# A change to a kernel

A Trainium2 kernel in Tile for eight cores. Each change is traced through the code before it is run; then its result is given, and at the end why.

## The inputs

From the reference program:

~~~python
kernel_name = 'mk_audio_tower_d1_tok_audfeat768_r4_790319'
~~~

The reference program's inputs, by name, type and shape, before any split over the cores:

~~~text
x: bfloat16 [64, 125, 192]
L0_tok_W_w: bfloat16 [192, 192]
L0_tok_W_b: bfloat16 [192]
L0_tok_b: bfloat16 [192]
L0_tok_V_w: bfloat16 [1, 192]
L0_tok_V_b: bfloat16 [1]
L0_tok_P_w: bfloat16 [192, 192]
L0_tok_P_b: bfloat16 [192]
L0_attn_w_q: bfloat16 [8, 192, 96]
L0_attn_w_k: bfloat16 [8, 192, 96]
L0_attn_w_v: bfloat16 [8, 192, 96]
L0_attn_w_o: bfloat16 [8, 96, 192]
L0_attn_rel_emb: bfloat16 [8, 199, 96, 1]
L0_ffn_gate_weight: bfloat16 [8, 192]
L0_ffn_gate_bias: bfloat16 [8]
L0_ffn_w1: bfloat16 [8, 128, 192]
L0_ffn_w2: bfloat16 [8, 192, 128]
L0_ffn_w3: bfloat16 [8, 128, 192]
L0_ffn_sw1: bfloat16 [128, 192]
L0_ffn_sw2: bfloat16 [192, 128]
L0_ffn_sw3: bfloat16 [128, 192]
~~~

## The kernel

This version passes the check below.

~~~python
import concourse.bass as bass
from concourse import mybir
from contextlib import ExitStack
BF = mybir.dt.bfloat16
F32 = mybir.dt.float32
HF = mybir.dt.float16
A = mybir.ActivationFunctionType
OP = mybir.AluOpType
X = mybir.AxisListType.X
NB = 8
S = 125
D = 192
H = 8
DH = 96
NP = 61
E = 8
T = NB * NP
HT = T // 2
SCALE = DH ** -0.5
AXES = ("core_a", "core_b", "hbm")
def input_shard_spec():
    spec = {"x": (AXES, None, None)}
    for n in ("L0_attn_w_q", "L0_attn_w_k", "L0_attn_w_v", "L0_attn_w_o", "L0_ffn_w1", "L0_ffn_w2", "L0_ffn_w3"):
        spec[n] = (AXES, None, None)
    return spec
def kernel(tc, ins, outs):
    nc = tc.nc
    V, S_, G, PE = nc.vector, nc.scalar, nc.gpsimd, nc.tensor
    group = [list(range(8))]
    ET = mybir.EngineType
    with ExitStack() as ctx:
        cst = ctx.enter_context(tc.tile_pool(name="cst", bufs=1))
        wrk = ctx.enter_context(tc.tile_pool(name="wrk", bufs=2))
        psp = ctx.enter_context(tc.tile_pool(name="psp", bufs=7, space=bass.MemoryType.PSUM))
        psa = ctx.enter_context(tc.tile_pool(name="psa", bufs=1, space=bass.MemoryType.PSUM))
        drm = ctx.enter_context(tc.tile_pool(name="drm", bufs=1, space=bass.MemoryType.DRAM))
        ctx.enter_context(tc.manual_schedule(engines={ET.PE, ET.Activation, ET.DVE, ET.Pool}))
        def mm():
            return psp.tile([128, 512], F32, name="mm")
        def tp(dt=BF):
            return psp.tile([128, 1024], dt, name="tp", tag="mm")
        def sb(shape, dt, name):
            return cst.tile(shape, dt, name=name)
        xr = sb([125, 2, 4, D], BF, "xr")
        xs = ins["x"].rearrange("b s d -> (b s) d").rearrange("(hf r j) d -> hf r j d", hf=2, j=4)
        wW = sb([96, 2, D], BF, "wW")
        rows = sb([16, D], BF, "rows")
        w3_ = sb([96, 3, 2, DH], BF, "w3_")
        wo = sb([96, D], BF, "wo")
        wP = sb([96, 2, D], BF, "wP")
        w13 = sb([128, 2, 2, D], BF, "w13")
        w2 = sb([96, 2, 2, 128], BF, "w2")
        rel = sb([128, H, DH], BF, "rel")
        gb = sb([128, E], BF, "gb")
        nc.sync.dma_start(out=xr[0:112, 0], in_=xs[0, 0:112])
        nc.scalar.dma_start(out=xr[112:125, 0], in_=xs[0, 112:125])
        nc.sync.dma_start(out=xr[0:112, 1], in_=xs[1, 0:112])
        nc.sync.dma_start(out=rows[8:9, :], in_=ins["L0_tok_W_b"][None, :])
        nc.sync.dma_start(out=rows[9:10, :], in_=ins["L0_tok_b"][None, :])
        nc.sync.dma_start(out=rows[10:11, :], in_=ins["L0_tok_V_w"][:, :])
        nc.sync.dma_start(out=rows[0:8, :], in_=ins["L0_ffn_gate_weight"][:, :])
        nc.sync.dma_start(out=wP[:], in_=ins["L0_tok_P_w"].rearrange("(c p) t -> p c t", c=2))
        nc.scalar.dma_start(out=wW[:], in_=ins["L0_tok_W_w"].rearrange("(c p) t -> p c t", c=2))
        nc.scalar.dma_start(out=xr[112:125, 1], in_=xs[1, 112:125])
        for i, n in enumerate(("L0_attn_w_q", "L0_attn_w_k", "L0_attn_w_v")):
            nc.scalar.dma_start(out=w3_[:, i], in_=ins[n][0].rearrange("(c p) d -> p c d", c=2))
        nc.scalar.dma_start(out=wo[:], in_=ins["L0_attn_w_o"][0])
        nc.sync.dma_start(out=rel[:], in_=ins["L0_attn_rel_emb"][:, 36:164, :, :].rearrange("h r d o -> r h (d o)"))
        for k, (a, b, c) in enumerate((
            (ins["L0_ffn_w1"][0], ins["L0_ffn_w3"][0], ins["L0_ffn_w2"][0]),
            (ins["L0_ffn_sw1"][:, :], ins["L0_ffn_sw3"][:, :], ins["L0_ffn_sw2"][:, :]),
        )):
            nc.sync.dma_start(out=w13[:, k, 0], in_=a)
            nc.sync.dma_start(out=w13[:, k, 1], in_=b)
            nc.sync.dma_start(out=w2[:, k], in_=c.rearrange("(c p) i -> p c i", c=2))
        ident = sb([128, 128], BF, "ident")
        idh = sb([128, 128], HF, "idh")
        maskT = sb([128, S], BF, "maskT")
        mhalf = sb([128, 4], F32, "mhalf")
        xTB = sb([128, 1000], BF, "xTB")
        PTB = sb([128, D], BF, "PTB")
        WTB = sb([128, D], BF, "WTB")
        xP = sb([S, NB, 194], HF, "xP")
        xPl = sb([S, NB, D], HF, "xPl")
        V.memset(ident[:], 0.0)
        wz = sb([128, 512], BF, "wz")
        V.memset(wz[:], 0.0)
        V.memset(WTB[64:128, :], 0.0)
        V.memset(PTB[64:128, :], 0.0)
        V.memset(maskT[:], 0.0)
        V.memset(xTB[64:128, :], 0.0)
        V.memset(xTB[64:65, :], 1.0)
        V.memset(mhalf[:], -0.5)
        V.memset(xP[:, :, 192:194], 1.0)
        G.affine_select(out=ident[:], in_=ident[:], compare_op=OP.not_equal, fill=1.0, base=0,
                        pattern=[[-1, 128]], channel_multiplier=1)
        for q in (0, 64):
            m = maskT[q:q + 64, :]
            G.affine_select(out=m, in_=m, compare_op=OP.is_ge, fill=-1e30, base=0, pattern=[[1, S]], channel_multiplier=-2)
            G.affine_select(out=m, in_=m, compare_op=OP.is_ge, fill=-1e30, base=3, pattern=[[-1, S]], channel_multiplier=2)
        G.dma_start(out=PTB[64:65, :], in_=ins["L0_tok_P_b"][None, :])
        G.dma_start(out=gb[:], in_=ins["L0_ffn_gate_bias"][None, :].to_broadcast([128, E]))
        tA = sb([128, T], HF, "tA")
        tE = sb([128, T], HF, "tE")
        tO = sb([128, T], HF, "tO")
        t2A = sb([128, T], HF, "t2A")
        t2E = sb([128, T], HF, "t2E")
        t2O = sb([128, T], HF, "t2O")
        brev = sb([128, H, NP], HF, "brev")
        sel = sb([128, 128], BF, "sel")
        perm = sb([128, 2, 2, 122], HF, "perm")
        tri = sb([128, E, E], F32, "tri")
        gb2 = sb([128, E], F32, "gb2")
        Pm = [sb([128, H, 64], HF, f"Pm{i}") for i in range(4)]
        def pool_consts_a():
            G.memset(tE[64:128, :], 0.0)
            G.memset(tO[0:64, :], 0.0)
            G.memset(brev[:], 0.0)
            G.memset(sel[:], 0.0)
            for o in (0, 64):
                G.affine_select(out=sel[:, o:o + 61], in_=sel[:, o:o + 61], compare_op=OP.not_equal, fill=1.0,
                                base=-60, pattern=[[1, 61]], channel_multiplier=1)
            for q in Pm:
                G.memset(q[:, :, 61:64], 0.0)
        def pool_consts_b():
            G.memset(t2E[64:128, :], 0.0)
            G.memset(t2O[0:64, :], 0.0)
            G.memset(perm[:], 0.0)
            for i in range(2):
                v = perm[i * 64:i * 64 + 61]
                G.affine_select(out=v, in_=v, compare_op=OP.not_equal, fill=1.0, base=i * 61,
                                pattern=[[122, 2], [-1, 2], [-2, 122]], channel_multiplier=1)
            G.tensor_tensor(gb2[:], gb[:], gb[:], OP.add)
            G.memset(tri[:], 1.0)
            G.affine_select(out=tri[:], in_=tri[:], compare_op=OP.is_gt, fill=0.0, base=0,
                            pattern=[[1, E], [-1, E]], channel_multiplier=0)
        pool_consts_a()
        def fill(n):
            w = psa.tile([128, 512], F32, name="warm", tag="acc")
            for i in range(n):
                PE.matmul(w[:], wz[:, 0:128], wz[:], start=True, stop=True)
        fill(9)
        smT = sb([128, 2, 16], BF, "smT")
        WTA = sb([128, D], BF, "WTA")
        PTA = sb([128, D], BF, "PTA")
        xTA = sb([128, 1000], BF, "xTA")
        def wtrans(src, tA_, tB_):
            t = tp()
            for c in range(2):
                PE.transpose(t[:, c * 96:c * 96 + 96], src[:, c, 0:128], ident[0:96, 0:96])
            for c in range(2):
                PE.transpose(t[0:64, 192 + c * 96:288 + c * 96], src[:, c, 128:192], ident[0:96, 0:96])
            V.tensor_copy(tA_[:], t[:, 0:192])
            V.tensor_copy(tB_[0:64, :], t[0:64, 192:384])
        for hf in range(2):
            ta = tp()
            tb = tp()
            cs_ = slice(hf * 500, hf * 500 + 500)
            for j in range(4):
                PE.transpose(ta[:, j * 126:j * 126 + S], xr[:, hf, j, 0:128], ident[0:S, 0:S])
            for j in range(4):
                PE.transpose(tb[0:64, j * 126:j * 126 + S], xr[:, hf, j, 128:192], ident[0:S, 0:S])
            V.tensor_copy(xTA[:, cs_].rearrange("p (r j) -> p j r", j=4),
                          ta[:, 0:504].rearrange("p (j r) -> p j r", j=4)[:, :, 0:S])
            S_.copy(xTB[0:64, cs_].rearrange("p (r j) -> p j r", j=4),
                    tb[0:64, 0:504].rearrange("p (j r) -> p j r", j=4)[:, :, 0:S])
            if hf == 0:
                wtrans(wW, WTA, WTB)
        t = tp()
        PE.transpose(t[:, 0:11], rows[0:11, 0:128], ident[0:11, 0:11])
        PE.transpose(t[0:64, 16:27], rows[0:11, 128:192], ident[0:11, 0:11])
        PE.transpose(t[64:128, 16:27], rows[0:11, 128:192], ident[0:11, 0:11])
        V.tensor_copy(smT[:, :, 0:11], t[:, 0:32].rearrange("p (a b) -> p a b", a=2)[:, :, 0:11])
        bias = sb([128, 2], F32, "bias")
        V.tensor_tensor(bias[:], smT[:, :, 8], smT[:, :, 9], OP.add)
        ATA = sb([128, 1000], HF, "ATA")
        ATB = sb([128, 500], HF, "ATB")
        for hf in range(2):
            cs_ = slice(hf * 500, hf * 500 + 500)
            p = mm()
            PE.matmul(p[:, 0:500], WTA[:, 0:128], xTA[:, cs_], start=True, stop=False)
            PE.matmul(p[:, 0:500], WTB[:, 0:128], xTB[:, cs_], start=False, stop=True)
            S_.activation(ATA[:, cs_], p[:, 0:500], A.Tanh, bias=bias[:, 0:1])
        pB = mm()
        for w, xx, st in ((WTA, xTA, True), (WTB, xTB, False)):
            for hf in range(2):
                PE.matmul(pB[hf * 64:hf * 64 + 64, 0:500], w[:, 128:192], xx[:, hf * 500:hf * 500 + 500], start=st, stop=not st)
        S_.activation(ATB[:], pB[:, 0:500], A.Tanh, bias=bias[:, 1:2])
        vrep = sb([128, 2, 64], BF, "vrep")
        V.tensor_copy(vrep[:], smT[:, :, 10:11].to_broadcast([128, 2, 64]))
        mineA = sb([128, 576], HF, "mineA")
        mineE = sb([128, 576], BF, "mineE")
        shW = sb([128, 576], BF, "shW")
        qkv = sb([96, 3, D], BF, "qkv")
        attnW = sb([128, H, 576], HF, "attnW")
        moeW = sb([128, E, 576], BF, "moeW")
        cc1 = tc.collective(replica_groups=group, shared_outs=[attnW[:], moeW[:]], sems=2)
        cc = cc1.__enter__()
        t = tp()
        for i in range(3):
            for c in range(2):
                PE.transpose(t[0:96, i * D + c * 96:i * D + c * 96 + 96], w3_[:, i, c, :], ident[0:96, 0:96])
        V.tensor_copy(qkv[:].rearrange("p a b -> p (a b)"), t[0:96, 0:576])
        def headw():
            p = mm()
            PE.matmul(p[:, 0:192], qkv[:, 1, 0:128], qkv[:, 0, :], start=True, stop=True)
            PE.matmul(p[:, 192:384], qkv[:, 2, 0:128], wo[:], start=True, stop=True)
            p2 = mm()
            PE.matmul(p2[0:64, 0:192], qkv[:, 1, 128:192], qkv[:, 0, :], start=True, stop=True)
            PE.matmul(p2[64:128, 0:192], qkv[:, 2, 128:192], wo[:], start=True, stop=True)
            V.tensor_copy(mineA[:, 0:384], p[:, 0:384])
            V.tensor_copy(mineA[:, 384:576], p2[:, 0:192])
            i1 = cc.remote_dma_broadcast_einops(attnW[:], mineA[:], remote_sem=cc.sems[0], repeat="R p f -> S p R f")
            return i1
        def expw(k, dst, eng):
            t = tp()
            for i in range(2):
                PE.transpose(t[:, i * 128:i * 128 + 128], w13[:, k, i, 0:128], ident[:])
                PE.transpose(t[:, 384 + i * 96:480 + i * 96], w2[:, k, i, :], ident[0:96, 0:96])
            for i in range(2):
                PE.transpose(t[i * 64:i * 64 + 64, 256:384], w13[:, k, i, 128:192], ident[:])
            if eng is V:
                V.tensor_copy(dst[:], t[:, 0:576])
            else:
                S_.copy(dst[:], t[:, 0:576])
        eb = sb([S, 4, 128], HF, "eb")
        ebT = sb([128, 4, S], HF, "ebT")
        def band():
            pl = mm()
            PE.matmul(pl[:, 0:500], ident[:], maskT[:, None, :].to_broadcast([128, 4, S]), start=True, stop=False)
            for hf in range(2):
                PE.matmul(pl[hf * 64:hf * 64 + 64, 0:500], vrep[:, 0, :], ATA[:, hf * 500:hf * 500 + 500], start=False, stop=False)
            for hf in range(2):
                r = slice(hf * 64, hf * 64 + 64)
                PE.matmul(pl[r, 0:500], vrep[r, 1, :], ATB[r, :], start=False, stop=True)
            nm = wrk.tile([128, 4], F32, name="nm")
            V.tensor_reduce(nm[:], pl[:, 0:500].rearrange("p (b t) -> p b t", b=4), X, OP.max, negate=True)
            for j in range(4):
                S_.activation(ebT[:, j, :], pl[:, j * S:j * S + S], A.Exp, bias=nm[:, j:j + 1])
        def band2():
            t = tp(HF)
            for j in range(4):
                PE.transpose(t[0:S, j * 128:j * 128 + 128], ebT[:, j, :], idh[:])
            V.tensor_copy(eb[:, :, 0:64], t[0:S, 0:512].rearrange("p (j q) -> p j q", j=4)[:, :, 0:64])
            V.tensor_copy(eb[:, :, 64:128], t[0:S, 0:512].rearrange("p (j q) -> p j q", j=4)[:, :, 64:128])
        def xproj(b2):
            p = mm()
            for i in range(2):
                c = slice((b2 * 2 + i) * S, (b2 * 2 + i) * S + S)
                PE.matmul(p[0:S, i * D:(i + 1) * D], xTA[:, c], PTA[:], start=True, stop=False)
                PE.matmul(p[0:S, i * D:(i + 1) * D], xTB[:, c], PTB[:], start=False, stop=True)
            bs, pv = slice(b2 * 2, b2 * 2 + 2), p[0:S, 0:2 * D].rearrange("p (a d) -> p a d", a=2)
            S_.copy(xP[:, bs, 0:192], pv)
            los[b2] = pv
        los = {}
        def xproj_lo(b2):
            bs = slice(b2 * 2, b2 * 2 + 2)
            V.tensor_tensor(xPl[:, bs, :], los[b2], xP[:, bs, 0:192], OP.subtract)
        def stats(src, n):
            st = wrk.tile([128, 6], F32, name="st", bufs=4)
            V.bn_stats(st[0:n], src)
            return st
        def layernorm(srcs, dsts, n, sts=None):
            mv = wrk.tile([128, 2, 2], F32, name="mv")
            sts = sts or [stats(srcs[g], n) for g in range(2)]
            for g in range(2):
                V.bn_aggr(mv[0:n, g, :], sts[g][0:n])
            ve = wrk.tile([128, 2], F32, name="ve")
            V.tensor_scalar(ve[0:n], mv[0:n, :, 1], 1e-5, None, OP.add)
            rs = wrk.tile([128, 2], F32, name="rs")
            G.tensor_tensor(rs[0:n], ve[0:n], mhalf[0:n, 0:2], OP.pow)
            yield
            for g in range(2):
                V.tensor_scalar(dsts[g], srcs[g], mv[0:n, g, 0:1], rs[0:n, g:g + 1], OP.subtract, OP.mult)
        h = sb([128, 4, D], F32, "h")
        hh = sb([128, 4, D], HF, "hh")
        hl = sb([128, 4, D], HF, "hl")
        xn = sb([128, 4, D], HF, "xn")
        u = sb([128, 12, T], HF, "u")
        Y = sb([128, 12, T], HF, "Y")
        h2 = sb([122, 4, D], F32, "h2")
        x2 = sb([122, 4, D], HF, "x2")
        def run(gen):
            for _ in gen:
                pass
        def tokens(f):
            gs_ = (2 * f, 2 * f + 1)
            ps, sts = [], []
            de = wrk.tile([128, 2], F32, name="de")
            rd = wrk.tile([128, 2], F32, name="rd")
            mv = wrk.tile([128, 2, 2], F32, name="mv1")
            for g in gs_:
                p = mm()
                for i in range(2):
                    b = g * 2 + i
                    w = eb[:, b % 4, (b // 4) * 64:(b // 4) * 64 + 64]
                    PE.matmul(p[i * 64:i * 64 + 64, 0:193], w, xP[:, b, 0:193], start=True, stop=False)
                    PE.matmul(p[i * 64:i * 64 + 64, 0:192], w, xPl[:, b, :], start=False, stop=True)
                ps.append(p)
            yield
            for k in range(2):
                sts.append(stats(ps[k][:, 0:192], 128))
                V.tensor_copy(de[:, k:k + 1], ps[k][:, 192:193])
            for k in range(2):
                V.bn_aggr(mv[:, k, :], sts[k][:])
            ve = wrk.tile([128, 2], F32, name="ve1")
            V.scalar_tensor_tensor(ve[:], de[:], 1e-5, de[:], OP.mult, OP.mult)
            V.tensor_tensor(ve[:], ve[:], mv[:, :, 1], OP.add)
            rs = wrk.tile([128, 2], F32, name="rs1")
            G.tensor_tensor(rs[:], ve[:], mhalf[:, 0:2], OP.pow)
            V.reciprocal(rd[:], de[:])
            yield
            for k, g in enumerate(gs_):
                V.tensor_scalar(xn[:, g, :], ps[k][:, 0:192], mv[:, k, 0:1], rs[:, k:k + 1], OP.subtract, OP.mult)
            for k, g in enumerate(gs_):
                S_.activation(h[:, g, :], ps[k][:, 0:192], A.Identity, scale=rd[:, k:k + 1])
            ff = slice(2 * f, 2 * f + 2)
            G.tensor_copy(hh[:, ff, :], h[:, ff, :])
            G.tensor_tensor(hl[:, ff, :], h[:, ff, :], hh[:, ff, :], OP.subtract)
            yield
            t = tp(HF)
            for k in range(2):
                g = 2 * f + k
                PE.transpose(t[:, k * 128:k * 128 + 128], xn[:, g, 0:128], idh[:])
            for k in range(2):
                g = 2 * f + k
                PE.transpose(t[0:64, 256 + k * 128:384 + k * 128], xn[:, g, 128:192], idh[:])
                PE.transpose(t[64:128, 256 + k * 128:384 + k * 128], xn[:, g, 128:192], idh[:])
            fs = slice(f * HT, f * HT + HT)
            tv = t[:, 0:512].rearrange("p (c b q) -> p c b q", c=2, b=4)
            V.tensor_copy(tA[:, fs].rearrange("p (b q) -> p b q", b=4), tv[:, 0, :, 0:61])
            V.tensor_copy(tE[0:64, fs].rearrange("p (b q) -> p b q", b=4), tv[0:64, 1, :, 0:61])
            V.tensor_copy(tO[64:128, fs].rearrange("p (b q) -> p b q", b=4), tv[64:128, 1, :, 0:61])
        es = sb([128, H], F32, "es")
        esb = sb([128, H], HF, "esb")
        def posbias0(a, b):
            V.tensor_reduce(es[:, a:b], rel[:, a:b, :], X, OP.add)
            if b == H:
                V.tensor_scalar(esb[:], es[:], 1.0 / SCALE, None, OP.mult)
        def posbias1():
            t = tp(HF)
            PE.transpose(t[0:8, 0:128], esb[:], idh[:])
            est = sb([8, 128], HF, "est")
            S_.copy(est[:], t[0:8, 0:128])
            esd = drm.tile([8, 128], HF, name="esd")
            nc.sync.dma_start(out=esd[:], in_=est[:])
            base = esd[:, :]
            for i0, n in ((0, 48), (48, 13)):
                src = bass.AP(tensor=base.tensor, offset=base.offset + i0 + 3, ap=[[1, n], [128, H], [1, NP]])
                nc.sync.dma_start(out=brev[i0:i0 + n], in_=src)
        V.tensor_copy(idh[:], ident[:])
        wtrans(wP, PTA, PTB)
        posbias0(0, 4)
        band()
        inc1 = headw()
        xproj(0)
        xproj(1)
        band2()
        xproj_lo(0)
        xproj_lo(1)
        xproj(2)
        xproj(3)
        t0, t1 = tokens(0), tokens(1)
        next(t0)
        posbias0(4, 8)
        next(t0)
        fill(3)
        posbias1()
        expw(0, mineE, S_)
        expw(1, shW, S_)
        xproj_lo(2)
        next(t0)
        xproj_lo(3)
        fill(1)
        run(t0)
        next(t1)
        next(t1)
        inc2 = cc.remote_dma_broadcast_einops(moeW[:], mineE[:], remote_sem=cc.sems[1], repeat="R p f -> S p R f")
        cc.wait_inc(cc.sems[0], inc1, acquire=[attnW[:]])
        cc.wait_inc(cc.sems[1], inc2, acquire=[moeW[:]])
        cc1.__exit__(None, None, None)
        VB = sb([128, 4, D], HF, "VB")
        aw = attnW[:].rearrange("p (a two) f -> p two a f", two=2)
        nc.sync.dma_start(out=VB[0:64], in_=aw[64:128, 0, :, 384:576])
        nc.sync.dma_start(out=VB[64:128], in_=aw[64:128, 1, :, 384:576])
        def uproj(f, jj, eng):
            fs = slice(f * HT, f * HT + HT)
            p = mm()
            for k in range(2):
                j = jj * 2 + k
                o = p[:, k * HT:k * HT + HT]
                if j < 8:
                    PE.matmul(o, attnW[:, j, 0:128], tA[:, fs], start=True, stop=False)
                    PE.matmul(o, attnW[:, j, 384:512], tE[:, fs], start=False, stop=True)
                else:
                    for c, (ws, tt) in enumerate((((128, 192), tA), ((512, 576), tE))):
                        for i in range(2):
                            hd = (j - 8) * 2 + i
                            PE.matmul(p[i * 64:i * 64 + 64, k * HT:k * HT + HT], attnW[:, hd, ws[0]:ws[1]], tt[:, fs],
                                      start=(c == 0), stop=(c == 1))
            ov, iv = u[:, jj * 2:jj * 2 + 2, fs], p[:, 0:T].rearrange("p (a t) -> p a t", a=2)
            if eng is V:
                V.tensor_copy(ov, iv)
            else:
                S_.copy(ov, iv)
        def sprod(g):
            p = mm()
            pv = p[:, 0:488]
            PE.matmul(pv, sel[:], brev[:].rearrange("p h k -> p (h k)"), start=True, stop=False)
            cbs = [slice((g * 2 + i) * 61, (g * 2 + i) * 61 + 61) for i in range(2)]
            for i in range(2):
                PE.matmul(p[i * 64:i * 64 + 61, 0:488], tA[:, cbs[i]], u[:, 0:8, cbs[i]], start=False, stop=False)
            for par, tt in ((0, tE), (1, tO)):
                for i in range(2):
                    ph = p[i * 64:i * 64 + 61, 0:488].rearrange("p (a two k) -> p two a k", two=2, k=61)
                    PE.matmul(ph[:, par], tt[:, cbs[i]], u[:, 8:12, cbs[i]], start=False, stop=(par == 1))
            return p
        def softmax(g, p):
            p3 = p[:, 0:488].rearrange("p (h k) -> p h k", h=H)
            mx = wrk.tile([128, H], BF, name="mx")
            V.tensor_reduce(mx[:], p3, X, OP.max, negate=True)
            return mx
        def expo(p, mx):
            PE.matmul(p[:, 0:488], ident[:], mx[:, :, None].to_broadcast([128, H, NP]), start=False, stop=True, skip_group_check=True)
            ex = wrk.tile([128, H, NP], HF, name="ex")
            S_.activation(ex[:], p[:, 0:488].rearrange("p (h k) -> p h k", h=H), A.Exp, scale=SCALE)
            return ex
        def softmax2(g, ex):
            den = wrk.tile([128, H], F32, name="den")
            V.tensor_reduce(den[:], ex[:], X, OP.add)
            V.reciprocal(den[:], den[:])
            G.tensor_tensor(Pm[g][:, :, 0:61], ex[:], den[:, :, None].to_broadcast([128, H, NP]), OP.mult)
        PTs = {}
        def ptrans(g):
            Pg = Pm[g]
            t = tp(HF)
            for hd in range(H):
                for i in range(2):
                    r = slice(i * 64, i * 64 + 64)
                    PE.transpose(t[r, hd * 64:hd * 64 + 64], Pg[r, hd, :], idh[r, r])
            PT = wrk.tile([128, H, 64], HF, name="PT")
            V.tensor_copy(PT[:].rearrange("p h q -> p (h q)"), t[:, 0:512])
            PTs[g] = PT
        def ypart(g):
            PT = PTs[g]
            pAs, pBs = [mm() for _ in range(2)], [mm() for _ in range(2)]
            rs = [slice(i * 64, i * 64 + 64) for i in range(2)]
            cbs = [slice((g * 2 + i) * 61, (g * 2 + i) * 61 + 61) for i in range(2)]
            for i in range(2):
                PE.matmul(pAs[i][:, 0:488], xn[rs[i], g, 0:128], PT[rs[i], :, 0:61], start=True, stop=True)
            for i in range(2):
                PTv = PT[rs[i]].rearrange("p (a two) q -> p two a q", two=2)
                for par in range(2):
                    PE.matmul(pBs[i][par * 64:par * 64 + 64, 0:HT], xn[rs[i], g, 128:192], PTv[:, par, :, 0:61],
                              start=True, stop=True)
            return pAs, pBs, cbs
        def yevA(y, sides=(0, 1)):
            for i in sides:
                S_.copy(Y[:, 0:8, y[2][i]], y[0][i][:, 0:488].rearrange("p (h q) -> p h q", h=8))
        def yevB(y, sides=(0, 1)):
            for i in sides:
                V.tensor_copy(Y[:, 8:12, y[2][i]], y[1][i][:, 0:HT].rearrange("p (h q) -> p h q", h=4))
        cwbs, cwhs, h2st = {}, {}, {}
        def oproj(f):
            for tau in range(2):
                k = 2 * f + tau
                p = mm()
                o = p[0:122, 0:192]
                for gl in range(2):
                    for i, part in enumerate((hh, hl)):
                        PE.matmul(o, perm[:, gl, tau, :], part[:, 2 * f + gl, :], start=(gl + i == 0), stop=False)
                tok = slice(f * HT + tau, f * HT + HT, 2)
                for j in range(12):
                    rhs = attnW[:, j, 192:384] if j < 8 else VB[:, j - 8, :]
                    PE.matmul(o, Y[:, j, tok], rhs, start=False, stop=(j == 11))
                yield
                h2st[k] = stats(o, 122)
                S_.copy(h2[:, k, :], o)
                yield
        def norm2(f):
            yield from layernorm([h2[:, 2 * f + k, :] for k in range(2)], [x2[:, 2 * f + k, :] for k in range(2)], 122,
                                 [h2st[2 * f + k] for k in range(2)])
            yield
            fs = slice(f * HT, f * HT + HT)
            t = tp(HF)
            for k in range(2):
                g = 2 * f + k
                PE.transpose(t[:, k * 122:k * 122 + 122], x2[:, g, 0:128], idh[0:122, 0:122])
            for k in range(2):
                g = 2 * f + k
                PE.transpose(t[0:64, 256 + k * 122:378 + k * 122], x2[:, g, 128:192], idh[0:122, 0:122])
                PE.transpose(t[64:128, 256 + k * 122:378 + k * 122], x2[:, g, 128:192], idh[0:122, 0:122])
            V.tensor_copy(t2A[:, fs], t[:, 0:HT])
            V.tensor_copy(t2E[0:64, fs], t[0:64, 256:256 + HT])
            V.tensor_copy(t2O[64:128, fs], t[64:128, 256:256 + HT])
            yield
        def route(f, eng):
            pg = mm()
            for k in range(2):
                c = slice(f * HT + k * 122, f * HT + k * 122 + 122)
                PE.matmul(pg[0:122, k * 8:k * 8 + 8], t2A[:, c], smT[:, 0, 0:8], start=True, stop=False)
                PE.matmul(pg[0:122, k * 8:k * 8 + 8], t2E[:, c], smT[:, 1, 0:8], start=False, stop=True)
            cw = wrk.tile([122, 2, E + 1], F32, name="cw")
            G.memset(cw[:, :, E:E + 1], 1e-6)
            th = wrk.tile([122, 2, E], F32, name="th")
            S_.activation(th[:].rearrange("p g e -> p (g e)"), pg[0:122, 0:16], A.Tanh, scale=0.5)
            yield
            sv = wrk.tile([122, 2, E], F32, name="sv")
            V.tensor_tensor(sv[:], th[:], gb2[0:122, None, :].to_broadcast([122, 2, E]), OP.add)
            yield
            gs = wrk.tile([122, 2, 4], F32, name="gs")
            s2_ = sv[:].rearrange("p g (a two) -> p g a two", two=2)
            V.tensor_tensor(gs[:], s2_[:, :, :, 0], s2_[:, :, :, 1], OP.add)
            def pair(v, n):
                return v[:, :, None, :].to_broadcast([122, 2, n, n]), v[:, :, :, None].to_broadcast([122, 2, n, n])
            eq8 = wrk.tile([122, 2, E, E], F32, name="eq8")
            gt8 = wrk.tile([122, 2, E, E], F32, name="gt8")
            bt4 = wrk.tile([122, 2, 4, 8], F32, name="bt4")
            V.tensor_tensor(eq8[:], *pair(sv, E), OP.is_equal)
            yield
            V.tensor_tensor(bt4[:, :, :, 4:8], *pair(gs, 4), OP.is_equal)
            V.tensor_tensor(bt4[:, :, :, 0:4], *pair(gs, 4), OP.is_gt)
            yield
            V.tensor_tensor(bt4[:, :, :, 4:8], bt4[:, :, :, 4:8], tri[0:122, None, 0:4, 0:4].to_broadcast([122, 2, 4, 4]), OP.mult)
            V.tensor_tensor(gt8[:], *pair(sv, E), OP.is_gt)
            yield
            rk4 = wrk.tile([122, 2, 4], F32, name="rk4")
            V.tensor_reduce(rk4[:], bt4[:], X, OP.add)
            V.tensor_tensor(eq8[:], eq8[:], tri[0:122, None, :, :].to_broadcast([122, 2, E, E]), OP.mult)
            yield
            gon = wrk.tile([122, 2, E], F32, name="gon")
            V.tensor_scalar(gon[:].rearrange("p g (a two) -> p g a two", two=2), rk4[:, :, :, None].to_broadcast([122, 2, 4, 2]),
                            1.5, None, OP.is_lt)
            V.tensor_tensor(gt8[:], gt8[:], eq8[:], OP.add)
            yield
            sc = wrk.tile([122, 2, E], F32, name="sc")
            V.tensor_scalar(sc[:], th[:], 0.5, 0.5, OP.mult, OP.add)
            V.tensor_tensor(gt8[:], gt8[:], gon[:, :, None, :].to_broadcast([122, 2, E, E]), OP.mult)
            yield
            V.tensor_tensor(sc[:], sc[:], gon[:], OP.mult)
            rk8 = wrk.tile([122, 2, E], F32, name="rk8")
            V.tensor_reduce(rk8[:], gt8[:], X, OP.add)
            yield
            V.scalar_tensor_tensor(cw[:, :, 0:E], rk8[:], 1.5, sc[:], OP.is_lt, OP.mult)
            yield
            cs = wrk.tile([122, 2], F32, name="cs")
            V.tensor_reduce(cs[:], cw[:], X, OP.add)
            yield
            V.reciprocal(cs[:], cs[:])
            yield
            cwh = wrk.tile([122, 2, E], HF, name="cwh")
            V.tensor_tensor(cwh[:], cw[:, :, 0:E], cs[:, :, None].to_broadcast([122, 2, E]), OP.mult)
            cwhs[f] = cwh
        def spread(f, e0):
            if f not in cwbs:
                cwbs[f] = wrk.tile([128, E, HT], HF, name="cwb")
            p = mm()
            for k in range(2):
                for tau in range(2):
                    c0 = k * HT + tau * 122
                    PE.matmul(p[:, c0:c0 + 122], cwhs[f][:, tau, e0 + k:e0 + k + 1].to_broadcast([122, 128]),
                              idh[0:122, 0:122], start=True, stop=True)
            S_.copy(cwbs[f][:, e0:e0 + 2, :], p[:, 0:T].rearrange("p (a t) -> p a t", a=2))
        outv = outs[0].rearrange("b p d -> (b p) d").rearrange("(r f s t) d -> f s r (t d)", r=8, f=2, t=2)
        every = [sb([122, 8, 2 * D], BF, f"every{f}") for f in range(2)]
        def moe(f, grp):
            fs = slice(f * HT, f * HT + HT)
            accf = psa.tile([128, 512], F32, name="accf", tag="acc")
            acc = accf[0:122, 0:384].rearrange("p (a d) -> p a d", a=2)
            def first(es_):
                p1, p3 = mm(), mm()
                for k, e in enumerate(es_):
                    w = shW if e < 0 else moeW[:, e]
                    o1 = p1[:, k * HT:k * HT + HT]
                    o3 = p3[:, k * HT:k * HT + HT]
                    PE.matmul(o1, w[:, 0:128], t2A[:, fs], start=True, stop=False)
                    PE.matmul(o1, w[:, 256:384], t2E[:, fs], start=False, stop=True)
                    PE.matmul(o3, w[:, 128:256], t2A[:, fs], start=True, stop=False)
                    PE.matmul(o3, w[:, 256:384], t2O[:, fs], start=False, stop=True)
                n = len(es_)
                sl = wrk.tile([128, 2, HT], HF, name="sl", bufs=3)
                S_.activation(sl[:, 0:n], p1[:, 0:n * HT].rearrange("p (a t) -> p a t", a=n), A.Silu)
                return sl, p3
            def mid(es_, sl, p3, eng):
                n = len(es_)
                if es_[0] >= 0:
                    sl2 = wrk.tile([128, 2, HT], HF, name="sl2", bufs=3)
                    eng.tensor_tensor(sl2[:, 0:n], sl[:, 0:n], cwbs[f][:, es_[0]:es_[0] + n, :], OP.mult)
                    sl = sl2
                ue = wrk.tile([128, 2, HT], HF, name="ue", bufs=3)
                V.tensor_tensor(ue[:, 0:n], sl[:, 0:n], p3[:, 0:n * HT].rearrange("p (a t) -> p a t", a=n), OP.mult)
                return ue
            def last(es_, ue):
                for k, e in enumerate(es_):
                    w = shW if e < 0 else moeW[:, e]
                    for tau in range(2):
                        PE.matmul(acc[:, tau, :], ue[:, k, tau * 122:tau * 122 + 122], w[:, 384:576],
                                  start=(e == grp[0][0] and tau == 0), stop=(e == grp[-1][-1]), skip_group_check=True)
            st = {}
            def fin():
                o = sb([122, 2, D], BF, f"o{f}")
                V.tensor_tensor(o[:], acc[:], h2[:, 2 * f:2 * f + 2, :], OP.add)
                return o
            def do(what, i, eng=V):
                if what == "first":
                    st[i] = first(grp[i])
                elif what == "mid":
                    st[i] = mid(grp[i], *st[i], eng)
                else:
                    last(grp[i], st[i])
            return do, fin
        def step(gen):
            try:
                next(gen)
                return None
            except StopIteration as s:
                return (s.value,)
        def steps(gen, n):
            for _ in range(n):
                if step(gen) is not None:
                    break
        uproj(0, 0, V)
        uproj(0, 1, S_)
        next(t1)
        uproj(0, 4, S_)
        uproj(0, 5, V)
        run(t1)
        uproj(0, 2, V)
        uproj(0, 3, S_)
        pool_consts_b()
        s0 = sprod(0)
        s1 = sprod(1)
        sm0 = softmax(0, s0)
        ex0 = expo(s0, sm0)
        uproj(1, 0, S_)
        sm1 = softmax(1, s1)
        ex1 = expo(s1, sm1)
        uproj(1, 4, S_)
        softmax2(0, ex0)
        uproj(1, 1, V)
        softmax2(1, ex1)
        uproj(1, 5, S_)
        uproj(1, 2, S_)
        uproj(1, 3, V)
        ptrans(0)
        s2 = sprod(2)
        y0 = ypart(0)
        sm2 = softmax(2, s2)
        yevA(y0)
        ptrans(1)
        ex2 = expo(s2, sm2)
        s3 = sprod(3)
        yevB(y0)
        y1 = ypart(1)
        sm3 = softmax(3, s3)
        yevA(y1)
        ex3 = expo(s3, sm3)
        yevB(y1)
        fill(1)
        softmax2(2, ex2)
        softmax2(3, ex3)
        run(oproj(0))
        n0 = norm2(0)
        next(n0)
        ptrans(2)
        fill(3)
        y2 = ypart(2)
        yevA(y2)
        next(n0)
        ptrans(3)
        run(n0)
        y3 = ypart(3)
        yevA(y3, (0,))
        yevB(y2)
        r0 = route(0, V)
        next(r0)
        yevA(y3, (1,))
        next(r0)
        yevB(y3, (0,))
        next(r0)
        yevB(y3, (1,))
        op1 = oproj(1)
        pairs = [[0, 1], [2, 3], [4, 5], [6, 7]]
        m0, fin0 = moe(0, [[-1]] + pairs)
        m0("first", 0)
        next(op1)
        steps(r0, 20)
        m0("mid", 0)
        next(op1)
        next(op1)
        run(op1)
        n1 = norm2(1)
        next(n1)
        spread(0, 0)
        spread(0, 2)
        m0("first", 1)
        m0("last", 0)
        next(n1)
        m0("first", 2)
        m0("mid", 1)
        spread(0, 4)
        run(n1)
        m0("first", 3)
        m0("mid", 2, G)
        r1 = route(1, V)
        next(r1)
        m0("last", 1)
        steps(r1, 4)
        spread(0, 6)
        m0("first", 4)
        m0("last", 2)
        m0("mid", 3, G)
        steps(r1, 5)
        m1, fin1 = moe(1, pairs + [[-1]])
        m1("first", 0)
        m0("last", 3)
        steps(r1, 20)
        m0("mid", 4, G)
        m1("first", 1)
        spread(1, 0)
        spread(1, 2)
        m0("last", 4)
        o0 = fin0()
        m1("mid", 0)
        m1("first", 2)
        spread(1, 4)
        spread(1, 6)
        m1("mid", 1, G)
        m1("last", 0)
        m1("first", 3)
        m1("last", 1)
        m1("mid", 2)
        m1("first", 4)
        m1("last", 2)
        m1("mid", 3)
        m1("mid", 4)
        m1("last", 3)
        m1("last", 4)
        o1 = fin1()
        cc2 = tc.collective(replica_groups=group, shared_outs=[every[0][:], every[1][:]], sems=4)
        cc = cc2.__enter__()
        def gather(f, o, parts, slots):
            incs = []
            for (a, b), s in zip(parts, slots):
                incs.append(cc.remote_dma_broadcast_einops(every[f][a:b], o[a:b].rearrange("p t d -> p (t d)"),
                                                           remote_sem=cc.sems[s], repeat="R p f -> S p R f"))
            for (a, b), s, inc in zip(parts, slots, incs):
                cc.wait_inc(cc.sems[s], inc, acquire=[every[f][a:b]])
                while a < b:
                    n = (b - a) // 16 * 16 or b - a
                    nc.sync.dma_start(out=outv[f, a:a + n], in_=every[f][a:a + n])
                    a += n
        gather(0, o0, ((0, 122),), (0,))
        gather(1, o1, ((0, 48), (48, 96), (96, 122)), (1, 2, 3))
        cc2.__exit__(None, None, None)
~~~

## The check

Each version is built for the chip and then run in the instruction-level simulator with its race detector on. The run must end, and the outputs must be finite and agree with the reference within bounds. A version can fail by a data race, a semaphore race, a deadlock, NaN or inf, wrong values, a read of memory that it has not written, or a refusal by the build. The simulator fills memory that was never written with NaN and refuses most reads of bytes that still belong to an earlier tile. Tile gives a tile its slot at its first write; tiles of one tag take their slots in the order in which the code first writes them, while other ready work may be reordered; a deadlock over slots is found when the kernel is built.

## Change 1, to the kernel above

~~~diff
--- before.py
+++ after.py
@@ -44,7 +44,8 @@
         xr = sb([125, 2, 4, D], BF, "xr")
         xs = ins["x"].rearrange("b s d -> (b s) d").rearrange("(hf r j) d -> hf r j d", hf=2, j=4)
         wW = sb([96, 2, D], BF, "wW")
-        rows = sb([16, D], BF, "rows")
+        rows = sb([9, D], BF, "rows")
+        brow = sb([2, D], BF, "brow")
         w3_ = sb([96, 3, 2, DH], BF, "w3_")
         wo = sb([96, D], BF, "wo")
         wP = sb([96, 2, D], BF, "wP")
@@ -55,9 +56,9 @@
         nc.sync.dma_start(out=xr[0:112, 0], in_=xs[0, 0:112])
         nc.scalar.dma_start(out=xr[112:125, 0], in_=xs[0, 112:125])
         nc.sync.dma_start(out=xr[0:112, 1], in_=xs[1, 0:112])
-        nc.sync.dma_start(out=rows[8:9, :], in_=ins["L0_tok_W_b"][None, :])
-        nc.sync.dma_start(out=rows[9:10, :], in_=ins["L0_tok_b"][None, :])
-        nc.sync.dma_start(out=rows[10:11, :], in_=ins["L0_tok_V_w"][:, :])
+        nc.sync.dma_start(out=brow[0:1, :], in_=ins["L0_tok_W_b"][None, :])
+        nc.sync.dma_start(out=brow[1:2, :], in_=ins["L0_tok_b"][None, :])
+        nc.sync.dma_start(out=rows[8:9, :], in_=ins["L0_tok_V_w"][:, :])
         nc.sync.dma_start(out=rows[0:8, :], in_=ins["L0_ffn_gate_weight"][:, :])
         nc.sync.dma_start(out=wP[:], in_=ins["L0_tok_P_w"].rearrange("(c p) t -> p c t", c=2))
         nc.scalar.dma_start(out=wW[:], in_=ins["L0_tok_W_w"].rearrange("(c p) t -> p c t", c=2))
@@ -65,6 +66,9 @@
         for i, n in enumerate(("L0_attn_w_q", "L0_attn_w_k", "L0_attn_w_v")):
             nc.scalar.dma_start(out=w3_[:, i], in_=ins[n][0].rearrange("(c p) d -> p c d", c=2))
         nc.scalar.dma_start(out=wo[:], in_=ins["L0_attn_w_o"][0])
+        tiny = sb([1, 2], F32, "tiny")
+        V.memset(tiny[:], 0.0)
+        S_.activation(tiny[:], tiny[:], A.Tanh)
         nc.sync.dma_start(out=rel[:], in_=ins["L0_attn_rel_emb"][:, 36:164, :, :].rearrange("h r d o -> r h (d o)"))
         for k, (a, b, c) in enumerate((
             (ins["L0_ffn_w1"][0], ins["L0_ffn_w3"][0], ins["L0_ffn_w2"][0]),
@@ -103,9 +107,7 @@
         tA = sb([128, T], HF, "tA")
         tE = sb([128, T], HF, "tE")
         tO = sb([128, T], HF, "tO")
-        t2A = sb([128, T], HF, "t2A")
-        t2E = sb([128, T], HF, "t2E")
-        t2O = sb([128, T], HF, "t2O")
+        t2 = sb([128, 2, T], HF, "t2")
         brev = sb([128, H, NP], HF, "brev")
         sel = sb([128, 128], BF, "sel")
         perm = sb([128, 2, 2, 122], HF, "perm")
@@ -123,8 +125,6 @@
             for q in Pm:
                 G.memset(q[:, :, 61:64], 0.0)
         def pool_consts_b():
-            G.memset(t2E[64:128, :], 0.0)
-            G.memset(t2O[0:64, :], 0.0)
             G.memset(perm[:], 0.0)
             for i in range(2):
                 v = perm[i * 64:i * 64 + 61]
@@ -139,8 +139,9 @@
             w = psa.tile([128, 512], F32, name="warm", tag="acc")
             for i in range(n):
                 PE.matmul(w[:], wz[:, 0:128], wz[:], start=True, stop=True)
-        fill(9)
-        smT = sb([128, 2, 16], BF, "smT")
+        fill(7)
+        smT = sb([128, 2, 10], BF, "smT")
+        bias = sb([128, 2], F32, "bias")
         WTA = sb([128, D], BF, "WTA")
         PTA = sb([128, D], BF, "PTA")
         xTA = sb([128, 1000], BF, "xTA")
@@ -152,6 +153,12 @@
                 PE.transpose(t[0:64, 192 + c * 96:288 + c * 96], src[:, c, 128:192], ident[0:96, 0:96])
             V.tensor_copy(tA_[:], t[:, 0:192])
             V.tensor_copy(tB_[0:64, :], t[0:64, 192:384])
+        def rtrans(src, n):
+            t = tp()
+            PE.transpose(t[:, 0:n], src[0:n, 0:128], ident[0:n, 0:n])
+            PE.transpose(t[0:64, 16:16 + n], src[0:n, 128:192], ident[0:n, 0:n])
+            PE.transpose(t[64:128, 16:16 + n], src[0:n, 128:192], ident[0:n, 0:n])
+            return t
         for hf in range(2):
             ta = tp()
             tb = tp()
@@ -166,13 +173,10 @@
                     tb[0:64, 0:504].rearrange("p (j r) -> p j r", j=4)[:, :, 0:S])
             if hf == 0:
                 wtrans(wW, WTA, WTB)
-        t = tp()
-        PE.transpose(t[:, 0:11], rows[0:11, 0:128], ident[0:11, 0:11])
-        PE.transpose(t[0:64, 16:27], rows[0:11, 128:192], ident[0:11, 0:11])
-        PE.transpose(t[64:128, 16:27], rows[0:11, 128:192], ident[0:11, 0:11])
-        V.tensor_copy(smT[:, :, 0:11], t[:, 0:32].rearrange("p (a b) -> p a b", a=2)[:, :, 0:11])
-        bias = sb([128, 2], F32, "bias")
-        V.tensor_tensor(bias[:], smT[:, :, 8], smT[:, :, 9], OP.add)
+                t = rtrans(brow, 2)
+                V.tensor_reduce(bias[:], t[:, 0:32].rearrange("p (a b) -> p a b", a=2)[:, :, 0:2], X, OP.add)
+        t = rtrans(rows, 9)
+        V.tensor_copy(smT[:, :, 0:9], t[:, 0:32].rearrange("p (a b) -> p a b", a=2)[:, :, 0:9])
         ATA = sb([128, 1000], HF, "ATA")
         ATB = sb([128, 500], HF, "ATB")
         for hf in range(2):
@@ -187,12 +191,12 @@
                 PE.matmul(pB[hf * 64:hf * 64 + 64, 0:500], w[:, 128:192], xx[:, hf * 500:hf * 500 + 500], start=st, stop=not st)
         S_.activation(ATB[:], pB[:, 0:500], A.Tanh, bias=bias[:, 1:2])
         vrep = sb([128, 2, 64], BF, "vrep")
-        V.tensor_copy(vrep[:], smT[:, :, 10:11].to_broadcast([128, 2, 64]))
-        mineA = sb([128, 576], HF, "mineA")
+        V.tensor_copy(vrep[:], smT[:, :, 8:9].to_broadcast([128, 2, 64]))
+        mineA = sb([128, 672], HF, "mineA")
         mineE = sb([128, 576], BF, "mineE")
         shW = sb([128, 576], BF, "shW")
         qkv = sb([96, 3, D], BF, "qkv")
-        attnW = sb([128, H, 576], HF, "attnW")
+        attnW = sb([128, H, 672], HF, "attnW")
         moeW = sb([128, E, 576], BF, "moeW")
         cc1 = tc.collective(replica_groups=group, shared_outs=[attnW[:], moeW[:]], sems=2)
         cc = cc1.__enter__()
@@ -207,9 +211,11 @@
             PE.matmul(p[:, 192:384], qkv[:, 2, 0:128], wo[:], start=True, stop=True)
             p2 = mm()
             PE.matmul(p2[0:64, 0:192], qkv[:, 1, 128:192], qkv[:, 0, :], start=True, stop=True)
-            PE.matmul(p2[64:128, 0:192], qkv[:, 2, 128:192], wo[:], start=True, stop=True)
+            PE.matmul(p2[64:128, 0:192], qkv[:, 1, 128:192], qkv[:, 0, :], start=True, stop=True)
+            for i in range(2):
+                PE.matmul(p2[i * 64:i * 64 + 64, 192:288], qkv[:, 2, 128:192], wo[:, i * 96:i * 96 + 96], start=True, stop=True)
             V.tensor_copy(mineA[:, 0:384], p[:, 0:384])
-            V.tensor_copy(mineA[:, 384:576], p2[:, 0:192])
+            V.tensor_copy(mineA[:, 384:672], p2[:, 0:288])
             i1 = cc.remote_dma_broadcast_einops(attnW[:], mineA[:], remote_sem=cc.sems[0], repeat="R p f -> S p R f")
             return i1
         def expw(k, dst, eng):
@@ -362,8 +368,8 @@
         xproj(3)
         t0, t1 = tokens(0), tokens(1)
         next(t0)
+        next(t0)
         posbias0(4, 8)
-        next(t0)
         fill(3)
         posbias1()
         expw(0, mineE, S_)
@@ -381,28 +387,35 @@
         cc1.__exit__(None, None, None)
         VB = sb([128, 4, D], HF, "VB")
         aw = attnW[:].rearrange("p (a two) f -> p two a f", two=2)
-        nc.sync.dma_start(out=VB[0:64], in_=aw[64:128, 0, :, 384:576])
-        nc.sync.dma_start(out=VB[64:128], in_=aw[64:128, 1, :, 384:576])
-        def uproj(f, jj, eng):
+        for i in range(2):
+            for c in range(2):
+                nc.sync.dma_start(out=VB[i * 64:i * 64 + 64, :, c * 96:c * 96 + 96], in_=aw[c * 64:c * 64 + 64, i, :, 576:672])
+        def uproj(f, jj, engs):
             fs = slice(f * HT, f * HT + HT)
-            p = mm()
-            for k in range(2):
-                j = jj * 2 + k
-                o = p[:, k * HT:k * HT + HT]
-                if j < 8:
-                    PE.matmul(o, attnW[:, j, 0:128], tA[:, fs], start=True, stop=False)
-                    PE.matmul(o, attnW[:, j, 384:512], tE[:, fs], start=False, stop=True)
+            ps = [mm(), mm()]
+            rs = [slice(c * 64, c * 64 + 64) for c in range(2)]
+            tb = (tE[0:64, fs], tO[64:128, fs])
+            for k in range(2):
+                o = [p[:, k * HT:k * HT + HT] for p in ps]
+                if jj < 4:
+                    for c in range(2):
+                        PE.matmul(o[c], attnW[:, (jj + c) * 2 + k, 0:128], tA[:, fs], start=True, stop=False)
+                    for c in range(2):
+                        PE.matmul(o[c], attnW[rs[c], (jj + c) * 2 + k, 384:512], tb[c], start=False, stop=True)
                 else:
-                    for c, (ws, tt) in enumerate((((128, 192), tA), ((512, 576), tE))):
+                    for c in range(2):
                         for i in range(2):
-                            hd = (j - 8) * 2 + i
-                            PE.matmul(p[i * 64:i * 64 + 64, k * HT:k * HT + HT], attnW[:, hd, ws[0]:ws[1]], tt[:, fs],
-                                      start=(c == 0), stop=(c == 1))
-            ov, iv = u[:, jj * 2:jj * 2 + 2, fs], p[:, 0:T].rearrange("p (a t) -> p a t", a=2)
-            if eng is V:
-                V.tensor_copy(ov, iv)
-            else:
-                S_.copy(ov, iv)
+                            PE.matmul(o[c][rs[i]], attnW[:, c * 4 + k * 2 + i, 128:192], tA[:, fs], start=True, stop=False)
+                    for c in range(2):
+                        for i in range(2):
+                            PE.matmul(o[c][rs[i]], attnW[rs[c], c * 4 + k * 2 + i, 512:576], tb[c], start=False, stop=True)
+            for c in range(2):
+                j = (jj + c) * 2
+                ov, iv = u[:, j:j + 2, fs], ps[c][:, 0:T].rearrange("p (a t) -> p a t", a=2)
+                if engs[c] is V:
+                    V.tensor_copy(ov, iv)
+                else:
+                    S_.copy(ov, iv)
         def sprod(g):
             p = mm()
             pv = p[:, 0:488]
@@ -490,16 +503,14 @@
                 g = 2 * f + k
                 PE.transpose(t[0:64, 256 + k * 122:378 + k * 122], x2[:, g, 128:192], idh[0:122, 0:122])
                 PE.transpose(t[64:128, 256 + k * 122:378 + k * 122], x2[:, g, 128:192], idh[0:122, 0:122])
-            V.tensor_copy(t2A[:, fs], t[:, 0:HT])
-            V.tensor_copy(t2E[0:64, fs], t[0:64, 256:256 + HT])
-            V.tensor_copy(t2O[64:128, fs], t[64:128, 256:256 + HT])
+            V.tensor_copy(t2[:, :, fs], t[:, 0:512].rearrange("p (c q) -> p c q", c=2)[:, :, 0:HT])
             yield
         def route(f, eng):
             pg = mm()
             for k in range(2):
                 c = slice(f * HT + k * 122, f * HT + k * 122 + 122)
-                PE.matmul(pg[0:122, k * 8:k * 8 + 8], t2A[:, c], smT[:, 0, 0:8], start=True, stop=False)
-                PE.matmul(pg[0:122, k * 8:k * 8 + 8], t2E[:, c], smT[:, 1, 0:8], start=False, stop=True)
+                PE.matmul(pg[0:122, k * 8:k * 8 + 8], t2[:, 0, c], smT[:, 0, 0:8], start=True, stop=False)
+                PE.matmul(pg[0:122, k * 8:k * 8 + 8], t2[0:64, 1, c], smT[0:64, 1, 0:8], start=False, stop=True)
             cw = wrk.tile([122, 2, E + 1], F32, name="cw")
             G.memset(cw[:, :, E:E + 1], 1e-6)
             th = wrk.tile([122, 2, E], F32, name="th")
@@ -573,10 +584,10 @@
                     w = shW if e < 0 else moeW[:, e]
                     o1 = p1[:, k * HT:k * HT + HT]
                     o3 = p3[:, k * HT:k * HT + HT]
-                    PE.matmul(o1, w[:, 0:128], t2A[:, fs], start=True, stop=False)
-                    PE.matmul(o1, w[:, 256:384], t2E[:, fs], start=False, stop=True)
-                    PE.matmul(o3, w[:, 128:256], t2A[:, fs], start=True, stop=False)
-                    PE.matmul(o3, w[:, 256:384], t2O[:, fs], start=False, stop=True)
+                    PE.matmul(o1, w[:, 0:128], t2[:, 0, fs], start=True, stop=False)
+                    PE.matmul(o3, w[:, 128:256], t2[:, 0, fs], start=True, stop=False)
+                    PE.matmul(o1, w[0:64, 256:384], t2[0:64, 1, fs], start=False, stop=True)
+                    PE.matmul(o3, w[64:128, 256:384], t2[64:128, 1, fs], start=False, stop=True)
                 n = len(es_)
                 sl = wrk.tile([128, 2, HT], HF, name="sl", bufs=3)
                 S_.activation(sl[:, 0:n], p1[:, 0:n * HT].rearrange("p (a t) -> p a t", a=n), A.Silu)
@@ -619,29 +630,23 @@
             for _ in range(n):
                 if step(gen) is not None:
                     break
-        uproj(0, 0, V)
-        uproj(0, 1, S_)
+        uproj(0, 0, (V, S_))
         next(t1)
-        uproj(0, 4, S_)
-        uproj(0, 5, V)
+        uproj(0, 4, (V, S_))
         run(t1)
-        uproj(0, 2, V)
-        uproj(0, 3, S_)
+        uproj(0, 2, (S_, V))
         pool_consts_b()
         s0 = sprod(0)
         s1 = sprod(1)
         sm0 = softmax(0, s0)
         ex0 = expo(s0, sm0)
-        uproj(1, 0, S_)
+        uproj(1, 0, (V, S_))
         sm1 = softmax(1, s1)
         ex1 = expo(s1, sm1)
-        uproj(1, 4, S_)
         softmax2(0, ex0)
-        uproj(1, 1, V)
+        uproj(1, 4, (V, S_))
         softmax2(1, ex1)
-        uproj(1, 5, S_)
-        uproj(1, 2, S_)
-        uproj(1, 3, V)
+        uproj(1, 2, (S_, V))
         ptrans(0)
         s2 = sprod(2)
         y0 = ypart(0)
@@ -684,11 +689,12 @@
         m0, fin0 = moe(0, [[-1]] + pairs)
         m0("first", 0)
         next(op1)
-        steps(r0, 20)
-        m0("mid", 0)
+        steps(r0, 7)
         next(op1)
         next(op1)
+        steps(r0, 20)
         run(op1)
+        m0("mid", 0)
         n1 = norm2(1)
         next(n1)
         spread(0, 0)
~~~

### Trace

1. The hunks, in order:
 - `rows` becomes 9 partitions. A new `brow` [2, D] takes the two biases, and `L0_tok_V_w` moves to `rows[8:9]`.
 - New `tiny` [1, 2]: a memset, then an in-place Tanh.
 - `t2A`/`t2E`/`t2O` merge into `t2` [128, 2, T]. Two Pool memsets go.
 - `fill(9)` becomes `fill(7)`; `smT` shrinks to [128, 2, 10]; `bias` is declared earlier.
 - `rtrans` is added and used for `brow` inside hf == 0 and for `rows` after the loop (tag mm).
 - `vrep` reads index 8. `mineA` and `attnW` rows grow from 576 to 672.
 - `headw` writes `p2[:, 0:288]`.
 - `posbias0(4, 8)` moves after the second `next(t0)`.
 - `VB` is loaded by four DMAs.
 - `uproj` handles two banks with K=64 halves; its calls are regrouped.
 - `norm2` writes `t2`; `route` and `moe` read it.
 - `steps(r0, …)` and `m0("mid", 0)` move around `op1`.

2. Small inputs. `brow[0:1]` and `brow[1:2]` are both written by sync DMAs before `rtrans(brow, 2)` reads `src[0:2]`. `rows[0:8]` and `rows[8:9]` cover all that `rtrans(rows, 9)` reads. With n=9 the transposes fill columns 0..8 and 16..24 of a bf16 PSUM tile. Does the odd count damage anything? The Trainium skill's PSUM page says an odd count of 2-byte transposed elements zeroes the half-word after the last. Those are columns 9 and 25, and the copy takes only `[:, :, 0:9]`. The starts, columns 0 and 16, are bytes 0 and 32, so pairs are aligned.

3. Bias. `V.tensor_reduce(bias[:], t[:, 0:32]…[:, :, 0:2], X, OP.add)` sums columns 0,1 and 16,17. All four are written on 128 partitions: the first transpose has 128 output rows, and the other two fill rows 0:64 and 64:128. The output is F32, so a low-precision accumulation check has nothing to catch. The value is the old `smT[..8] + smT[..9]`. `vrep` reads `smT[:, :, 8:9]`, now V_w, and the gate stays at 0:8. Column 9 of `smT` is never written; no line reads it.

4. `tiny`. `V.memset(tiny[:], 0.0)` precedes the activation, which reads and writes the same [1, 2] SBUF bytes; nothing later reads it. Legal operands, closed.

5. Head weights. `p2` rows 0:64 and 64:128, columns 0:192, both hold the k·q rows 128..191. Columns 192:288 hold the v·o rows 128..191 times `wo[:, 0:96]` in the low half and `wo[:, 96:192]` in the high half. Each matmul is its own start/stop group, so a later `start=True` clearing written-bits costs no data. `V.tensor_copy(mineA[:, 384:672], p2[:, 0:288])` is 288 columns on both sides, all written. `mineA[:, 0:384]` is unchanged, so all 672 columns sent by the broadcast are initialised. `attnW` is [128, 8, 672], matching "R p f -> S p R f". The semaphore, `inc1` and the wait lines stay, acquiring `attnW[:]`.

6. `VB`. Does the column order survive? For i, c: destination `VB[i*64.., :, c*96..]` is [64, 4, 96]; source `aw[c*64.., i, :, 576:672]` is [64, 4, 96]. Half c holds output columns c*96 onward, head parity i. Old `VB[0:64]` was parity 0 with 192 columns; the two c pieces rebuild it. Partitions come from dim 0 on both sides. The loads follow both `wait_inc` calls, and `oproj` reads `VB` through a Tile dependency.

7. `uproj` indices. jj=0: c=0 gives heads 0,1 and c=1 gives 2,3. jj=2 gives 4..7. jj=4: hd = c*4 + k*2 + i runs 0..7, stored at u rows 8,9 for c=0 and 10,11 for c=1. The old jj=4 and 5 gave hd=(j-8)*2+i, the same. Calls 0, 2, 4 per f cover u 0:12 before `sprod` for that half.

8. `uproj` operands. c=1 multiplies `attnW[64:128, …, 384:512]` by `tO[64:128, fs]`. Are those the same numbers as the low half? `tokens` transposes `xn[:, g, 128:192]` to `t[0:64]` and `t[64:128]`, copying to `tE[0:64]` and `tO[64:128]`; step 5 duplicated the weights. Both operands start at partition 64. The dropped high half of the product was multiplied by `tE[64:128]` zeros. For jj=4, columns 512:576 are k rows 128..191, still inside 384:576.

9. Row tiles and banks. The Trainium skill's PSUM page warns that different row tiles writing one bank × quadrant can collide. Here row tile 0 writes only `ps[0]` and row tile 64 only `ps[1]`, which are separate live tiles, one bank each. The 128-row matmul before each occupies both row halves. For k=1, is the k=0 group still open when `start=True` clears the bank's bits? All k=0 accumulations are issued before k=1 starts, and that page says PSUM writes land in issue order. Closed by the `for k` loop being outermost.

10. PSUM slots: 7 of tag mm. Before `uproj(0, 0)` t1 holds two banks; the pair makes four. Their readers, the V and S copies, precede `next(t1)`. `uproj(0, 4)` makes at most six live with those reads delayed, the transposed `t` of t1 seven, and all earlier readers come earlier in code than `uproj(0, 2)`. At `uproj(1, 0)` only `s1` remains to be read later, so three. No first write has seven tiles whose last use comes later. The extra `rtrans` tile in hf == 0 is read at once. The earlier peak is `xproj(2)`, `xproj(3)`, t0's two, and short-lived `posbias1`/`expw` tiles, unaltered by moving `posbias0`, which has no PSUM tile. `posbias1` still follows the `esb` write.

11. `t2`. `t2[:, :, fs]` is [128, 2, 244]; the source is (2, 256) cut to 0:244, columns 0:244 and 256:500. The second block is written on both 64-row halves. `route` uses `t2[0:64, 1, c]` with `smT[0:64, 1, 0:8]`, both from partition 0. In `moe`, `w[0:64, 256:384]` is w1's tail (i=0 in `expw`) and `w[64:128, 256:384]` is w3's (i=1), matched with the halves of `t2`. Without the zero rows nothing reads uninitialised bytes. o1 and o3 lie in different banks `p1` and `p3`; the interleaving keeps start before accumulate in each, and row tile 64 touches only `p3`.

12. `op1` reorder. `oproj` yields after matmuls and after the copy, per tau: next gives tau 0's matmuls, next its copy, next tau 1's matmuls, `run` the last copy. `m0("first", 0)` holds `p3` until `mid`, now after `run(op1)`; only one `op1` bank is live beside it. `mid` uses no `cwbs` for group -1. `r0` finishes in `steps(r0, 20)`, so `cwhs[0]` exists before `spread(0, 0)`. `m0("last", 0)` still follows `mid`.

13. Weighing. The space growth is 1536 bytes for `attnW` and small change elsewhere, with no total near the limit. The riskiest new access is `attnW[rs[c], …]` against `tO[64:128]` in two banks; it is closed by the duplicated `p2` rows and by one bank per row tile. No fault was found, so the forecast is that the version passes.

Verdict before the run: it passes the check (chance of passing: 88 in 100).

### Result

The version passed the check.

## Why change 1 passed

A near version failed with a data race:

~~~text
concourse.bass_interp.WorkerRaceCondition: Worker process crashed during simulation: 1 (exit code 1), 2 (exit code 1), 3 (exit code 1), 4 (exit code 1), 5 (exit code 1), 6 (exit code 1), 7 (exit code 1), 8 (exit code 1)
[cut]
~~~

From that version to this one (the hunks that bear on the fault; 3 others are left out):

~~~diff
--- before.py
+++ after.py
@@ -115,4 +116,6 @@
         Pm = [sb([128, H, 64], HF, f"Pm{i}") for i in range(4)]
         def pool_consts_a():
+            G.memset(tE[64:128, :], 0.0)
+            G.memset(tO[0:64, :], 0.0)
             G.memset(brev[:], 0.0)
             G.memset(sel[:], 0.0)
@@ -333,5 +336,6 @@
             tv = t[:, 0:512].rearrange("p (c b q) -> p c b q", c=2, b=4)
             V.tensor_copy(tA[:, fs].rearrange("p (b q) -> p b q", b=4), tv[:, 0, :, 0:61])
-            V.tensor_copy(tB[:, fs].rearrange("p (b q) -> p b q", b=4), tv[:, 1, :, 0:61])
+            V.tensor_copy(tE[0:64, fs].rearrange("p (b q) -> p b q", b=4), tv[0:64, 1, :, 0:61])
+            V.tensor_copy(tO[64:128, fs].rearrange("p (b q) -> p b q", b=4), tv[64:128, 1, :, 0:61])
         es = sb([128, H], F32, "es")
         esb = sb([128, H], HF, "esb")
@@ -387,29 +391,30 @@
             for c in range(2):
                 nc.sync.dma_start(out=VB[i * 64:i * 64 + 64, :, c * 96:c * 96 + 96], in_=aw[c * 64:c * 64 + 64, i, :, 576:672])
-        def uproj(f, jj, eng):
+        def uproj(f, jj, engs):
             fs = slice(f * HT, f * HT + HT)
-            p = mm()
-            os_ = [p[:, k * HT:k * HT + HT] for k in range(2)]
-            if jj < 4:
-                for k in range(2):
-                    PE.matmul(os_[k], attnW[:, jj * 2 + k, 0:128], tA[:, fs], start=(k == 0), stop=False, skip_group_check=True)
-                for k in range(2):
-                    r = slice(k * 64, k * 64 + 64)
-                    PE.matmul(os_[k], attnW[r, jj * 2 + k, 384:512], tB[r, fs], start=False, stop=True, skip_group_check=True)
-            else:
-                for k in range(2):
-                    for i in range(2):
-                        PE.matmul(os_[k][i * 64:i * 64 + 64], attnW[:, (jj - 4) * 4 + k * 2 + i, 128:192], tA[:, fs],
-                                  start=(k == 0), stop=False, skip_group_check=True)
-                for k in range(2):
-                    r = slice(k * 64, k * 64 + 64)
-                    for i in range(2):
-                        PE.matmul(os_[k][i * 64:i * 64 + 64], attnW[r, (jj - 4) * 4 + k * 2 + i, 512:576], tB[r, fs],
-                                  start=False, stop=True, skip_group_check=True)
-            ov, iv = u[:, jj * 2:jj * 2 + 2, fs], p[:, 0:T].rearrange("p (a t) -> p a t", a=2)
-            if eng is V:
-                V.tensor_copy(ov, iv)
-            else:
-                S_.copy(ov, iv)
+            ps = [mm(), mm()]
+            rs = [slice(c * 64, c * 64 + 64) for c in range(2)]
+            tb = (tE[0:64, fs], tO[64:128, fs])
+            for k in range(2):
+                o = [p[:, k * HT:k * HT + HT] for p in ps]
+                if jj < 4:
+                    for c in range(2):
+                        PE.matmul(o[c], attnW[:, (jj + c) * 2 + k, 0:128], tA[:, fs], start=True, stop=False)
+                    for c in range(2):
+                        PE.matmul(o[c], attnW[rs[c], (jj + c) * 2 + k, 384:512], tb[c], start=False, stop=True)
+                else:
+                    for c in range(2):
+                        for i in range(2):
+                            PE.matmul(o[c][rs[i]], attnW[:, c * 4 + k * 2 + i, 128:192], tA[:, fs], start=True, stop=False)
+                    for c in range(2):
+                        for i in range(2):
+                            PE.matmul(o[c][rs[i]], attnW[rs[c], c * 4 + k * 2 + i, 512:576], tb[c], start=False, stop=True)
+            for c in range(2):
+                j = (jj + c) * 2
+                ov, iv = u[:, j:j + 2, fs], ps[c][:, 0:T].rearrange("p (a t) -> p a t", a=2)
+                if engs[c] is V:
+                    V.tensor_copy(ov, iv)
+                else:
+                    S_.copy(ov, iv)
         def sprod(g):
             p = mm()
@@ -419,9 +424,8 @@
             for i in range(2):
                 PE.matmul(p[i * 64:i * 64 + 61, 0:488], tA[:, cbs[i]], u[:, 0:8, cbs[i]], start=False, stop=False)
-            for par in range(2):
-                r = slice(par * 64, par * 64 + 64)
+            for par, tt in ((0, tE), (1, tO)):
                 for i in range(2):
                     ph = p[i * 64:i * 64 + 61, 0:488].rearrange("p (a two k) -> p two a k", two=2, k=61)
-                    PE.matmul(ph[:, par], tB[r, cbs[i]], u[r, 8:12, cbs[i]], start=False, stop=(par == 1))
+                    PE.matmul(ph[:, par], tt[:, cbs[i]], u[:, 8:12, cbs[i]], start=False, stop=(par == 1))
             return p
         def softmax(g, p):
~~~

The place most easily broken is `uproj`, which change 1 splits into half-height products: rows 0:64 from `tE[0:64, fs]` and rows 64:128 from `tO[64:128, fs]`. The deciding rule is on the Trainium skill's PSUM page: TensorE writes from different row tiles of one tiling mode into one bank × quadrant can collide, and software must keep them apart. `ps = [mm(), mm()]` does so: half c writes only `ps[c]`, a bank of its own. The next trip of `for k` begins with 128-row products, which use both row halves.

The near version made one bank, `p = mm()`, and issued `attnW[r, jj * 2 + k, 384:512]` with r = 0:64, then 64:128, into `os_[0]` and `os_[1]`. The columns are disjoint but the bank and the quadrants are the same. Its `sprod` did likewise, with `tB[r, cbs[i]]` for both parities into one `p`. Here `sprod` multiplies all 128 rows, with the unused halves held at zero by `G.memset(tE[64:128, :], 0.0)` and `G.memset(tO[0:64, :], 0.0)`.

The message says `WorkerRaceCondition` on workers 1 to 8 and is cut before any pair. `uproj`, which comes first in the code, is the likely place of the first report. No run that repairs only one of the two places is shown.

On a chip. No chip run of this version is shown, and a pass in the simulator leaves that open.

The trace in hindsight. The forecast was right. Step 9 decided it: it applied the row-tile rule to `uproj` and closed on "separate live tiles, one bank each". Step 11 made the same test for `p1` and `p3` in `moe`. Step 8 misnames one thing: columns 512:576 are q columns 128..191 of the k·q product, and k rows 128..191 are the partitions that hold them. The trace did not examine `sprod`, which change 1 leaves at full height; the near version's halved form of it writes one bank and the same quadrants from both row halves, so it carries the same hazard. The pass settles the slot count of step 10 for this build.

To carry over. When full-height matmuls are split into row halves at partitions 0 and 64, check that no two products of one tiling mode from different halves write the same PSUM bank and quadrants without synchronization between them, even in disjoint columns.
